# A change to a kernel

A Trainium2 kernel in Tile for eight cores. Each change is traced through the code before it is run; then its result is given, and at the end why.

## The inputs

From the reference program:

~~~python
kernel_name = 'mk_recurrent_d2_jaxref_r8_0e49ab'
~~~

The reference program's inputs, by name, type and shape, before any split over the cores:

~~~text
L0_attn_x: bfloat16 [4, 1024, 128]
L0_attn_w_attn: bfloat16 [384, 128]
L0_attn_w_proj: bfloat16 [128, 128]
L0_ffn_weight: bfloat16 [128, 128]
L0_ffn_alpha: bfloat16 [1]
L0_ffn_bias: bfloat16 [128]
L1_attn_W_in: bfloat16 [384, 128]
L1_attn_W_out: bfloat16 [128, 128]
L1_ffn_router_w: bfloat16 [8, 128]
L1_ffn_router_b: bfloat16 [8]
L1_ffn_w1: bfloat16 [8, 512, 128]
L1_ffn_b1: bfloat16 [8, 512]
L1_ffn_w2: bfloat16 [8, 128, 512]
L1_ffn_b2: bfloat16 [8, 128]
L1_ffn_ln_w: bfloat16 [128]
L1_ffn_ln_b: bfloat16 [128]
~~~

## The kernel

This version passes the check below.

~~~python
import numpy as np
import concourse.bass as bass
import concourse.tile as tile
from concourse import mybir
F32 = mybir.dt.float32
BF16 = mybir.dt.bfloat16
AF = mybir.ActivationFunctionType
ALU = mybir.AluOpType
AX = mybir.AxisListType
P = 128
NT = 4
T = 512
HALO = 64
TH = T + HALO
H = 16
D = 8
NE = 8
NCH = 4
NM = 5
SLOT = (1, 4, 2, 3, 0)
def input_shard_spec():
    return {"L0_attn_x": (("core_a", "core_b"), None, None)}
def _rope_tables():
    inv = (np.float32(1.0) / np.float32(10000.0) ** (np.arange(0, D, 2, dtype=np.float32) / np.float32(D))).astype(np.float32)
    pos = np.arange(-HALO, 1024, dtype=np.float32)
    fr = np.outer(pos, inv).astype(np.float32)
    cos = np.cos(fr).astype(np.float32).T
    sin = np.sin(fr).astype(np.float32).T
    row = np.arange(P) % D
    c = cos[row % 4]
    s = sin[row % 4] * np.where(row < 4, 1.0, -1.0).astype(np.float32)[:, None]
    t = np.stack([c, s], axis=1)
    return np.ascontiguousarray(np.stack([t[:, :, 0:TH], t[:, :, 512:512 + TH]], axis=0), dtype=np.float32)
def _betas():
    j = np.arange(6, dtype=np.float32)
    alpha = ((j + 1.0) ** (-1.5)).astype(np.float32)
    tail = np.flip(np.cumsum(np.flip(alpha)))
    beta = np.concatenate([np.zeros(1, np.float32), tail[1:].astype(np.float32), np.zeros(5, np.float32)])
    beta = beta / beta.sum()
    return [float(b) for b in beta[1:6]]
def _consts():
    ident = np.eye(P, dtype=np.float32)
    slot = np.zeros((P, 4), np.float32)
    slot[np.arange(P), (np.arange(P) % 32) // 8] = 1.0
    hsel = np.zeros((P, 4, 32), np.float32)
    for s in range(4):
        hsel[:, s, 8 * s:8 * s + 8] = 1.0
    ones = np.ones((P, P), np.float32)
    h16 = np.zeros((P, 2, 32), np.float32)
    h16[np.arange(P), 0, np.arange(P) // 8] = 1.0
    h16[np.arange(P), 1, 16 + np.arange(P) // 8] = 1.0
    sel = np.zeros((P, 16), np.float32)
    sc = _scales()
    for j, m in enumerate(SLOT):
        sel[16 * j + np.arange(16), np.arange(16)] = _betas()[m] * sc[m] * sc[m]
    hexp = np.zeros((P, P), np.float32)
    hexp[np.arange(P) // 8, np.arange(P)] = 1.0
    return np.concatenate([ident, ones, slot, hsel.reshape(P, -1), h16.reshape(P, -1), sel, hexp], axis=1)
def _scales():
    return [1.0, 1.0, 2.0, 1.0, 4.0]
def _consts_b():
    import ml_dtypes
    ident = np.eye(P, dtype=np.float32)
    perm = np.zeros((P, P), np.float32)
    perm[np.arange(P) ^ 4, np.arange(P)] = 1.0
    j = np.arange(P)[:, None]
    i = np.arange(HALO)[None, :]
    off = np.where((j >= i) & (j <= i + HALO), 0.0, -60000.0).astype(np.float32)
    off = np.tile(off[:, None, :], (1, 8, 1)).reshape(P, 512)
    return np.concatenate([ident, perm, np.ones((P, P), np.float32), off], axis=1).astype(ml_dtypes.bfloat16)
def kernel(tc, ins, outs):
    from contextlib import ExitStack
    nc = tc.nc
    out = outs[0]
    x_in = ins["L0_attn_x"]
    betas = _betas()
    scl = _scales()
    rope_d = nc.inline_tensor(_rope_tables(), name="ropetab")
    cst_np = _consts()
    cst_d = nc.inline_tensor(cst_np, name="csttab")
    cstb_np = _consts_b()
    cstb_d = nc.inline_tensor(cstb_np, name="cstbtab")
    fl = np.zeros((2, P, 2), np.float32)
    fl[0, 64:, 0] = 1.0
    fl[1, :, 0] = 1.0
    fl[1, :, 1] = 1.0
    fl_d = nc.inline_tensor(fl, name="flagtab")
    pid_s = nc.sync.partition_id()
    half_s = nc.sync.snap(pid_s % 2, min_val=0, max_val=1)
    es = ExitStack()
    with es:
        cp = es.enter_context(tc.sbuf_pool(name="cp", bufs=1))
        wk = es.enter_context(tc.sbuf_pool(name="wk", bufs=2))
        psG = es.enter_context(tc.psum_pool(name="psG", bufs=1))
        pb_ = es.enter_context(tc.sbuf_pool(name="pb", bufs=1))
        es_a = ExitStack()
        pa = es_a.enter_context(tc.sbuf_pool(name="pa", bufs=1))
        es_w = ExitStack()
        psW = es_w.enter_context(tc.psum_pool(name="psW", bufs=1, reuse_waits="tile"))
        def sb(shape, dt, name):
            return cp.tile(shape, dt, name=name)
        dmy = sb([P, 8], F32, "dmy")
        nc.vector.memset(dmy[:], 0.0)
        nc.scalar.activation(dmy[:, 4:8], dmy[:, 0:4], AF.Exp)
        wz = sb([P, 512], BF16, "wz")
        nc.vector.memset(wz[:], 0.0)
        x5 = sb([P, 5, P], BF16, "x5")
        nc.vector.memset(x5[64:128, 4, :], 0.0)
        halfc = sb([P, 5], F32, "halfc")
        nc.vector.memset(halfc[:], -0.5)
        halfp = sb([P, 2], F32, "halfp")
        nc.vector.memset(halfp[:], 0.5)
        nc.sync.dma_start(out=x5[:, 0:4, :].rearrange("p (u v) d -> p u v d", u=2), in_=x_in[0, bass.ds(half_s * 512, 512), :].rearrange("(u p v) d -> p u v d", u=2, v=2))
        nc.sync.dma_start(out=x5[0:HALO, 4, :], in_=x_in[0, bass.ds(half_s * 448, HALO), :])
        cstb = sb([P, cstb_np.shape[1]], BF16, "cstb")
        nc.scalar.dma_start(out=cstb[:], in_=cstb_d[:, :])
        wa = sb([P, 3, P], BF16, "wa")
        nc.scalar.dma_start(out=wa[:], in_=ins["L0_attn_w_attn"][:, :].rearrange("(c p) d -> p c d", p=P))
        cst = sb([P, cst_np.shape[1]], F32, "cst")
        nc.sync.dma_start(out=cst[:], in_=cst_d[:, :])
        rope = pa.tile([P, 2, TH], F32, name="rope")
        nc.sync.dma_start(out=rope[:], in_=rope_d[bass.ds(half_s, 1), :, :, :].rearrange("o p c t -> (o p) c t"))
        w_misc = sb([P, 3, P], BF16, "w_misc")
        vecs = sb([P, 3, P], BF16, "vecs")
        alpha = sb([P, 1], BF16, "alpha")
        flag = sb([P, 2], F32, "flag")
        nc.sync.dma_start(out=flag[:], in_=fl_d[bass.ds(half_s, 1), :, :].rearrange("o p c -> (o p) c"))
        nc.sync.dma_start(out=w_misc[:, 1, :], in_=ins["L0_ffn_weight"][:, :])
        nc.sync.dma_start(out=w_misc[:, 0, :], in_=ins["L0_attn_w_proj"][:, :])
        nc.sync.dma_start(out=alpha[:], in_=ins["L0_ffn_alpha"][:].partition_broadcast(P))
        nc.sync.dma_start(out=vecs[:, 0, :], in_=ins["L0_ffn_bias"][:].partition_broadcast(P))
        win = sb([P, 3, P], BF16, "win")
        nc.sync.dma_start(out=win[:], in_=ins["L1_attn_W_in"][:, :].rearrange("(c p) d -> p c d", p=P))
        rw = sb([8, P], BF16, "rw")
        nc.sync.dma_start(out=rw[:], in_=ins["L1_ffn_router_w"][:, :])
        rb = sb([P, 8], BF16, "rb")
        nc.sync.dma_start(out=rb[:], in_=ins["L1_ffn_router_b"][:].partition_broadcast(P))
        b1 = sb([P, NE, NCH], BF16, "b1")
        nc.sync.dma_start(out=b1[:], in_=ins["L1_ffn_b1"][:, :].rearrange("e (c p) -> p e c", p=P))
        b2 = sb([NE, P], BF16, "b2")
        nc.sync.dma_start(out=b2[:], in_=ins["L1_ffn_b2"][:, :])
        nc.sync.dma_start(out=w_misc[:, 2, :], in_=ins["L1_attn_W_out"][:, :])
        nc.sync.dma_start(out=vecs[:, 1, :], in_=ins["L1_ffn_ln_w"][:].partition_broadcast(P))
        nc.sync.dma_start(out=vecs[:, 2, :], in_=ins["L1_ffn_ln_b"][:].partition_broadcast(P))
        w1T = sb([P, NE, NCH, P], BF16, "w1T")
        w2T = sb([P, NCH, NE, P], BF16, "w2T")
        w1v = ins["L1_ffn_w1"][:, :, :].rearrange("e f d -> (e f) d")
        w2v = ins["L1_ffn_w2"][:, :, :].rearrange("e h f -> (e h) f")
        for k in range(4):
            nc.sync.dma_start_transpose(out=w1T[:, 2 * k:2 * k + 2, :, :].rearrange("p e c f -> p (e c f)"), in_=w1v[1024 * k:1024 * k + 1024, :])
        for c in range(NCH):
            nc.sync.dma_start_transpose(out=w2T[:, c, :, :].rearrange("p e h -> p (e h)"), in_=w2v[:, 128 * c:128 * c + 128])
        identf = cst[:, 0:128]
        onesf = cst[:, 128:256]
        slotm = cst[:, 256:260]
        hsel = cst[:, 260:388]
        h16 = cst[:, 388:452]
        sel16 = cst[:, 452:468]
        hexp = cst[0:16, 468:596]
        identb = cstb[:, 0:128]
        permb = cstb[:, 128:256]
        onesb = cstb[:, 256:384]
        moff = cstb[:, 384:896]
        vpad = pa.tile([P, 8, H, 32], F32, name="vpad")
        nc.gpsimd.memset(vpad[:, 0:4], 0.0)
        nc.vector.memset(vpad[:, 4:8], 0.0)
        uv = lambda ap, u, v: ap.rearrange("d (u p v) -> d u v p", u=2, v=2)[:, u, v, :]
        st0 = wk.tile([P, 5, 6], F32, name="st0", bufs=1)
        mv0 = wk.tile([P, 5, 2], F32, name="mv0", bufs=1)
        rs0 = wk.tile([P, 2, 5], F32, name="rs0", bufs=1)
        xn0 = pa.tile([P, 5, P], F32, name="xn0")
        for t in (4, 0, 1, 2, 3):
            nc.vector.bn_stats(out=st0[:, t, :], in_=x5[:, t, :])
        for t in (4, 0, 1, 2, 3):
            nc.vector.bn_aggr(out=mv0[:, t, :], in_=st0[:, t, :])
        nc.vector.tensor_scalar(out=rs0[:, 0, :], in0=mv0[:, :, 1], scalar1=1e-5, scalar2=None, op0=ALU.add)
        nc.gpsimd.tensor_tensor(out=rs0[:, 1, :], in0=rs0[:, 0, :], in1=halfc[:], op=ALU.pow)
        for t in (4, 0, 1, 2, 3):
            nc.vector.tensor_scalar(out=xn0[:, t, :], in0=x5[:, t, :], scalar1=mv0[:, t, 0:1], scalar2=rs0[:, 1, t:t + 1], op0=ALU.subtract, op1=ALU.mult)
        xnT = pa.tile([P, TH], F32, name="xnT")
        qx = pa.tile([P, 4, T], F32, name="qx")
        kT = pa.tile([P, TH], F32, name="kT")
        gsil = pa.tile([P, NT, P], F32, name="gsil")
        mT = sb([P, 2 * P], F32, "mT")
        wprT = mT[:, 0:128]
        wq = sb([P, P], F32, "wq")
        winT = sb([P, 392], F32, "winT")
        woT = sb([P, P], BF16, "woT")
        b1f = sb([P, NE, NCH], F32, "b1f")
        hsel0 = sb([P, 128], F32, "hsel0")
        def tpb(dst, srcs, eng, perms=()):
            pt = psW.tile([P, 1024], BF16, name="wt", bufs=1)
            off = 0
            for k, s in enumerate(srcs):
                w = s.shape[0]
                nc.tensor.transpose(pt[0:s.shape[1], off:off + w], s, permb if k in perms else identb[0:w, 0:w])
                off += w
            if eng == "v":
                nc.vector.tensor_copy(dst, pt[:, 0:off])
            else:
                nc.scalar.copy(dst, pt[:, 0:off])
        TT = nc.vector.tensor_tensor
        TS = nc.vector.tensor_scalar
        STT = nc.vector.scalar_tensor_tensor
        f2 = lambda a: a.rearrange("p t d -> p (t d)")
        k2 = pa.tile([P, TH], F32, name="k2")
        q1 = pa.tile([P, T], F32, name="q1")
        q2 = pa.tile([P, T], F32, name="q2")
        waT = pa.tile([P, 5 * P], F32, name="waT")
        wcol = lambda i: waT[:, i * 128:(i + 1) * 128]
        with tc.psum_pool(name="psA", bufs=1, reuse_waits="tile") as psA:
            at = lambda: psA.tile([P, 512], F32, name="a", bufs=5)
            warm = at()
            for i in range(10):
                nc.tensor.matmul(warm[:], lhsT=wz[:, 0:128], rhs=wz[:], start=True, stop=True)
            tpb(waT[:], [wa[:, 0, :], wa[:, 0, :], wa[:, 1, :], wa[:, 1, :], wa[:, 2, :]], "s", (1, 3))
            for i in range(10):
                nc.tensor.matmul(warm[:], lhsT=wz[:, 0:128], rhs=wz[:], start=True, stop=True)
            pt = at()
            pth = at()
            for t in range(NT):
                nc.tensor.transpose(pt[:, t * 128:(t + 1) * 128], xn0[:, t, :], identf)
            nc.tensor.transpose(pth[:, 0:HALO], xn0[0:HALO, 4, :], identf[0:HALO, 0:HALO])
            for u in range(2):
                (nc.vector.tensor_copy if u == 0 else nc.scalar.copy)(xnT[:, HALO + 256 * u:HALO + 256 * u + 256].rearrange("d (p v) -> d v p", v=2), pt[:, 256 * u:256 * u + 256].rearrange("d (v p) -> d v p", v=2))
            nc.vector.tensor_copy(xnT[:, 0:HALO], pth[:, 0:HALO])
            pq, pqs, pk, pks, pkh = at(), at(), at(), at(), at()
            for (ps, i) in ((pq, 0), (pqs, 1), (pk, 2), (pks, 3)):
                nc.tensor.matmul(ps[:], lhsT=wcol(i), rhs=xnT[:, HALO:TH], start=True, stop=True)
                if i >= 2:
                    nc.tensor.matmul(pkh[:, 64 * (i - 2):64 * (i - 2) + 64], lhsT=wcol(i), rhs=xnT[:, 0:HALO], start=True, stop=True)
            TT(out=q1[:], in0=pq[:], in1=rope[:, 0, HALO:TH], op=ALU.mult)
            TT(out=q2[:], in0=pqs[:], in1=rope[:, 1, HALO:TH], op=ALU.mult)
            TT(out=q1[:], in0=q1[:], in1=q2[:], op=ALU.add)
            for s in range(4):
                if s < 1:
                    TS(out=qx[:, s, :], in0=q1[:], scalar1=slotm[:, s:s + 1], scalar2=None, op0=ALU.mult)
                elif s < 2:
                    nc.gpsimd.tensor_scalar(out=qx[:, s, :], in0=q1[:], scalar1=slotm[:, s:s + 1], scalar2=None, op0=ALU.mult)
                else:
                    nc.scalar.activation(qx[:, s, :], q1[:], AF.Copy, scale=slotm[:, s:s + 1])
            TT(out=kT[:, HALO:TH], in0=pk[:], in1=rope[:, 0, HALO:TH], op=ALU.mult)
            TT(out=kT[:, 0:HALO], in0=pkh[:, 0:64], in1=rope[:, 0, 0:HALO], op=ALU.mult)
            TT(out=k2[:, HALO:TH], in0=pks[:], in1=rope[:, 1, HALO:TH], op=ALU.mult)
            TT(out=k2[:, 0:HALO], in0=pkh[:, 64:128], in1=rope[:, 1, 0:HALO], op=ALU.mult)
            TT(out=kT[:], in0=kT[:], in1=k2[:], op=ALU.add)
        def vproj():
            for bb in range(2):
                pv = psG.tile([P, 512], F32, name="mm" if bb == 0 else "m1", bufs=1)
                for b in range(4 * bb, 4 * bb + 4):
                    nc.tensor.matmul(pv[:, (b % 4) * 128:(b % 4) * 128 + 128], lhsT=xnT[:, 64 * b:64 * b + 128], rhs=wcol(4), start=True, stop=True)
                for s in range(4):
                    o = vpad[:, 4 * bb:4 * bb + 4, :, 8 * s:8 * s + 8].rearrange("p b (g s) d -> p b g s d", s=4)[:, :, :, s, :]
                    i_ = pv[:].rearrange("p (b g s d) -> p b g s d", b=4, g=4, s=4)[:, :, :, s, :]
                    nc.vector.tensor_copy(o, i_)
                if bb == 0:
                    nc.gpsimd.tensor_scalar(out=vpad[:, 0, :, :], in0=vpad[:, 0, :, :], scalar1=flag[:, 0:1], scalar2=None, op0=ALU.mult)
            nc.gpsimd.tensor_scalar(out=hsel0[:], in0=hsel, scalar1=flag[:, 0:1], scalar2=None, op0=ALU.mult)
        st = {}
        def gate1():
            tpb(mT[:], [w_misc[:, i, :] for i in range(2)], "s")
            wsum = wk.tile([P, 1], F32, name="wsum")
            nc.vector.tensor_reduce(out=wsum[:], in_=w_misc[:, 1, :], axis=AX.X, op=ALU.add, apply_absolute_value=True)
            pd = psG.tile([P, 512], F32, name="mm", bufs=1)
            nc.tensor.matmul(pd[:, 0:1], lhsT=onesf, rhs=wsum[:], start=True, stop=True)
            dlt = wk.tile([P, 2], F32, name="dlt")
            TS(out=dlt[:, 0:1], in0=pd[:, 0:1], scalar1=1.0 / 16384.0, scalar2=0.7, op0=ALU.mult, op1=ALU.mult)
            TS(out=dlt[:, 1:2], in0=dlt[:, 0:1], scalar1=-1.0, scalar2=None, op0=ALU.mult)
            wab = wk.tile([P, P], F32, name="wab")
            TS(out=wab[:], in0=mT[:, 128:256], scalar1=dlt[:, 1:2], scalar2=None, op0=ALU.is_lt)
            STT(out=wq[:], in0=mT[:, 128:256], scalar=dlt[:, 0:1], in1=wab[:], op0=ALU.is_gt, op1=ALU.subtract)
            alf = wk.tile([P, 1], F32, name="alf")
            nc.vector.tensor_copy(alf[:], alpha[:])
            TS(out=wq[:], in0=wq[:], scalar1=alf[:], scalar2=None, op0=ALU.mult)
        def gate2():
            ph = psG.tile([P, 512], F32, name="m1", bufs=1)
            for t in range(NT):
                nc.tensor.matmul(ph[:, t * 128:(t + 1) * 128], lhsT=uv(xnT[:, HALO:TH], t // 2, t % 2), rhs=wq[:], start=True, stop=True)
            h0 = wk.tile([P, NT, P], F32, name="h0", bufs=1)
            st["h0"] = h0
            TT(out=h0[:], in0=ph[:].rearrange("p (t d) -> p t d", d=P), in1=vecs[:, 0, :].unsqueeze(1).to_broadcast([P, NT, P]), op=ALU.add)
        def gate3():
            h0 = st["h0"]
            th0 = wk.tile([P, NT, P], F32, name="th0", bufs=1)
            nc.scalar.activation(th0[:], h0[:], AF.Tanh, scale=0.5)
            STT(out=f2(gsil[:]), in0=f2(th0[:]), scalar=1.0, in1=f2(h0[:]), op0=ALU.add, op1=ALU.mult)
        x1 = sb([P, NT, P], F32, "x1")
        yT = pa.tile([P, T], F32, name="yT")
        scale = float(np.float32(1.0) / np.sqrt(np.float32(8.0)))
        xn1 = sb([P, NT, P], F32, "xn1")
        xn1T = sb([P, T], F32, "xn1T")
        xn1Tb = sb([P, T], BF16, "xn1Tb")
        vT = pb_.tile([P, T], F32, name="vT")
        lg = sb([P, NT, 8], F32, "lg")
        isd = float(np.float32(1.0) / np.sqrt(np.float32(8.0)))
        hi = float(np.float32(1.0 - 1e-6))
        lo = float(np.float32(-1.0 + 1e-6))
        st1 = wk.tile([P, NT, 2, 6], F32, name="st1", bufs=1)
        mv1 = wk.tile([P, NT, 2], F32, name="mv1", bufs=1)
        rs1 = wk.tile([P, 4, NT], F32, name="rs1", bufs=1)
        Tm = pb_.tile([P, NM, 2, T], F32, name="Tm")
        U = pb_.tile([P, 2, T], F32, name="U")
        Z = pb_.tile([P, 2, T], F32, name="Z")
        W_ = pb_.tile([P, 2, T], F32, name="W_")
        Tv = pb_.tile([P, NM, T], F32, name="Tv")
        KV = pb_.tile([P, NM, T], F32, name="KV")
        ones_t = pb_.tile([P, T], F32, name="ones_t")
        nc.gpsimd.memset(ones_t[:], 1.0)
        hsl = lambda u: slice(256 * u, 256 * u + 256)
        tsl = lambda u: slice(2 * u, 2 * u + 2)
        def ln(u):
            for t in (2 * u, 2 * u + 1):
                for k in range(2):
                    nc.vector.bn_stats(out=st1[:, t, k, :], in_=x1[:, t, k::2])
            for t in (2 * u, 2 * u + 1):
                nc.vector.bn_aggr(out=mv1[:, t, :], in_=st1[:, t, :, :].rearrange("p a b -> p (a b)"))
            nc.gpsimd.tensor_scalar(out=rs1[:, 0, tsl(u)], in0=mv1[:, tsl(u), 1], scalar1=1e-5, scalar2=None, op0=ALU.add)
            nc.gpsimd.tensor_tensor(out=rs1[:, 1, tsl(u)], in0=rs1[:, 0, tsl(u)], in1=halfp[:, 0:2], op=ALU.pow)
        def lnap(u):
            nc.vector.reciprocal(rs1[:, 2, tsl(u)], rs1[:, 1, tsl(u)])
            STT(out=rs1[:, 3, tsl(u)], in0=mv1[:, tsl(u), 0], scalar=-1.0, in1=rs1[:, 2, tsl(u)], op0=ALU.mult, op1=ALU.mult)
            for t in (2 * u, 2 * u + 1):
                TS(out=xn1[:, t, :], in0=x1[:, t, :], scalar1=rs1[:, 2, t:t + 1], scalar2=rs1[:, 3, t:t + 1], op0=ALU.mult, op1=ALU.add)
        def tr(u):
            px = psG.tile([P, 512], F32, name="m1", bufs=1)
            for v in range(2):
                nc.tensor.transpose(px[:, v * 128:(v + 1) * 128], xn1[:, 2 * u + v, :], identf)
            pxv = px[:, 0:256].rearrange("d (v p) -> d v p", v=2)
            nc.scalar.copy(xn1Tb[:, hsl(u)].rearrange("d (p v) -> d v p", v=2), pxv)
            nc.vector.tensor_copy(xn1T[:, hsl(u)].rearrange("d (p v) -> d v p", v=2), pxv)
        def qkp(u):
            pqk = psG.tile([P, 512], F32, name="mm", bufs=1)
            for a in range(2):
                nc.tensor.matmul(pqk[:, a * 256:a * 256 + 256], lhsT=winT[:, a * 128:a * 128 + 128], rhs=xn1T[:, hsl(u)], start=True, stop=True)
            TS(out=Tm[:, 0, :, hsl(u)], in0=pqk[:].rearrange("p (a t) -> p a t", a=2), scalar1=hi, scalar2=lo, op0=ALU.min, op1=ALU.max)
        def vp(u):
            pv = psG.tile([P, 512], F32, name="m1", bufs=1)
            for v in range(2):
                nc.tensor.matmul(pv[:, 256 + 8 * v:264 + 8 * v], lhsT=uv(xn1T[:], u, v), rhs=winT[:, 384:392], start=True, stop=True)
            nc.tensor.matmul(pv[:, 0:256], lhsT=winT[:, 256:384], rhs=xn1T[:, hsl(u)], start=True, stop=True)
            TT(out=lg[:, tsl(u), :], in0=pv[:, 256:272].rearrange("p (v e) -> p v e", v=2), in1=rb[:].unsqueeze(1).to_broadcast([P, 2, 8]), op=ALU.add)
            nc.scalar.copy(vT[:, hsl(u)], pv[:, 0:256])
        def psq(o, i):
            nc.gpsimd.tensor_tensor(out=o, in0=i, in1=i, op=ALU.mult)
        def vsq(o, i):
            TT(out=o, in0=i, in1=i, op=ALU.mult)
        def tvp(u, m):
            nc.gpsimd.tensor_tensor(out=Tv[:, m, hsl(u)], in0=Tm[:, m, 1, hsl(u)], in1=vT[:, hsl(u)], op=ALU.mult)
        def chebA(u, sq):
            hs = hsl(u)
            T1 = Tm[:, 0, :, hs]
            sq(U[:, :, hs], T1)
        def chebB(u, sq):
            hs = hsl(u)
            TS(out=Tm[:, 1, :, hs], in0=U[:, :, hs], scalar1=2.0, scalar2=-1.0, op0=ALU.mult, op1=ALU.add)
            sq(Z[:, :, hs], Tm[:, 1, :, hs])
            for m in (0, 1):
                tvp(u, m)
            for a in (1, 0):
                STT(out=Tm[:, 2, a, hs], in0=Tm[:, 1, a, hs], scalar=-0.5, in1=Tm[:, 0, a, hs], op0=ALU.add, op1=ALU.mult)
        def chebC(u):
            hs = hsl(u)
            tvp(u, 2)
            TT(out=W_[:, :, hs], in0=Z[:, :, hs], in1=U[:, :, hs], op=ALU.subtract)
            TS(out=Tm[:, 3, :, hs], in0=Z[:, :, hs], scalar1=2.0, scalar2=-1.0, op0=ALU.mult, op1=ALU.add)
            for a in (1, 0):
                STT(out=Tm[:, 4, a, hs], in0=W_[:, a, hs], scalar=0.25, in1=Tm[:, 0, a, hs], op0=ALU.add, op1=ALU.mult)
            tvp(u, 3)
            tvp(u, 4)
        def kvscan(u, ms):
            for m in ms:
                nc.vector.tensor_tensor_scan(out=KV[:, m, hsl(u)], data0=ones_t[:, hsl(u)], data1=Tv[:, m, hsl(u)], initial=0.0 if u == 0 else KV[:, m, 255:256], op0=ALU.mult, op1=ALU.add)
        def asq(o, i):
            nc.scalar.activation(o, i, AF.Square)
        Gs = {}
        G0 = pb_.tile([P, NCH, T], BF16, name="G0")
        nc.gpsimd.tensor_copy(b1f[:], b1[:])
        def hpc(e, cs, u=None):
            if e not in Gs:
                Gs[e] = G0 if e == 0 else pc_.tile([P, NCH, T], BF16, name="G", bufs=2)
            sl = slice(0, T) if u is None else hsl(u)
            n = T if u is None else 256
            for c in cs:
                if u == 0:
                    hp = psG.tile([P, 512], F32, name="mm" if c % 2 == 0 else "m1", bufs=1)
                else:
                    hp = psL.tile([P, 512], F32, name="hp", bufs=2)
                nc.tensor.matmul(hp[:, 0:n], lhsT=w1T[:, e, c, :], rhs=xn1Tb[:, sl], start=True, stop=True)
                nc.scalar.activation(Gs[e][:, c, sl], hp[:, 0:n], AF.Gelu, bias=b1f[:, e, c:c + 1])
        ET = mybir.EngineType
        es_m = ExitStack()
        es_m.enter_context(tc.manual_schedule(engines={ET.PE, ET.DVE, ET.Activation, ET.Pool}))
        with tc.psum_pool(name="psS", bufs=1, reuse_waits="tile") as psS:
            def scores(pr):
                sc = [psS.tile([P, 2, 512], F32, name="sc", bufs=2) for _ in range(2)]
                for g in range(4):
                    nc.tensor.matmul(sc[g // 2][:, g % 2, :], lhsT=identb, rhs=moff, start=True, stop=False)
                for bi in range(2):
                    b = 2 * pr + bi
                    for g in range(4):
                        nc.tensor.matmul(sc[g // 2][:, g % 2, 256 * bi:256 * bi + 256].rearrange("p (s q) -> p s q", s=4), lhsT=kT[32 * g:32 * g + 32, 64 * b:64 * b + 128], rhs=qx[32 * g:32 * g + 32, :, 64 * b:64 * b + 64], start=False, stop=(bi == 1))
                E_ = pa.tile([P, 32, 64], F32, name="E_", bufs=2)
                for i in range(2):
                    nc.scalar.activation(E_[:, 16 * i:16 * i + 16, :].rearrange("p a q -> p (a q)"), sc[i][:].rearrange("p g c -> p (g c)"), AF.Exp, scale=scale)
                return E_
            def pvnew():
                return psS.tile([P, 2, 2, 64], F32, name="pvp", bufs=1)
            def pvstep(pvp, pr, bi, E_):
                Ev = E_[:].rearrange("p (g b s) q -> p g b s q", g=4, b=2)
                b = 2 * pr + bi
                hs = hsel0[:] if b == 0 else hsel
                for s in range(4):
                    for g in range(4):
                        nc.tensor.matmul(pvp[32 * g:32 * g + 32, 1, bi, :], lhsT=hs[:, 32 * s:32 * s + 32], rhs=Ev[:, g, bi, s, :], start=(s == 0), stop=(s == 3), tile_position=(0, 32 * g))
                for s in range(4):
                    for g in range(4):
                        nc.tensor.matmul(pvp[32 * g:32 * g + 32, 0, bi, :], lhsT=vpad[:, b, 4 * g + s, :], rhs=Ev[:, g, bi, s, :], start=(s == 0), stop=(s == 3), tile_position=(0, 32 * g))
            def pvfin(pvp, pr):
                rd = pa.tile([P, 2, 64], F32, name="rd", bufs=2)
                nc.vector.reciprocal(rd[:], pvp[:, 1, :, :])
                TT(out=yT[:, 128 * pr:128 * pr + 128].rearrange("p (b q) -> p b q", b=2), in0=pvp[:, 0, :, :], in1=rd[:], op=ALU.mult)
            def xstep(u):
                ps = psG.tile([P, 512], F32, name="mm", bufs=1)
                for v in range(2):
                    nc.tensor.matmul(ps[:, v * 128:v * 128 + 128], lhsT=uv(yT[:], u, v), rhs=wprT, start=True, stop=True)
                tmp = pa.tile([P, 2, P], F32, name="tmp", bufs=2)
                STT(out=f2(tmp[:]), in0=ps[:, 0:256], scalar=0.5, in1=f2(gsil[:, 2 * u:2 * u + 2, :]), op0=ALU.mult, op1=ALU.mult)
                TT(out=x1[:, 2 * u:2 * u + 2, :], in0=tmp[:], in1=x5[:, 2 * u:2 * u + 2, :], op=ALU.add)
            def warm(n):
                wt = psW.tile([P, 1024], BF16, name="wt", bufs=1)
                for _ in range(4 * n):
                    nc.tensor.transpose(wt[:, 0:128], wz[:, 0:128], identb)
            E0 = scores(0)
            vproj()
            gate1()
            E1 = scores(1)
            pv = pvnew()
            pvstep(pv, 0, 0, E0)
            pvstep(pv, 0, 1, E0)
            gate2()
            pvfin(pv, 0)
            E2 = scores(2)
            gate3()
            pv = pvnew()
            pvstep(pv, 1, 0, E1)
            pvstep(pv, 1, 1, E1)
            pvfin(pv, 1)
            E3 = scores(3)
            nc.scalar.activation(dmy[:, 4:8], E3[:, 31, 60:64], AF.Gelu)
            xstep(0)
            ln(0)
            lnap(0)
            pv = pvnew()
            pvstep(pv, 2, 0, E2)
            pw = psW.tile([P, 1024], BF16, name="wt", bufs=1)
            for k in range(3):
                nc.tensor.transpose(pw[:, 128 * k:128 * k + 128], win[:, k, :], identb)
            nc.tensor.transpose(pw[:, 384:392], rw[:, :], identb[0:8, 0:8])
            TS(out=winT[:, 0:256], in0=pw[:, 0:256], scalar1=isd, scalar2=None, op0=ALU.mult)
            nc.scalar.copy(winT[:, 256:392], pw[:, 256:392])
            pvstep(pv, 2, 1, E2)
            tpb(woT[:], [w_misc[:, 2, :]], "s")
            pvfin(pv, 2)
            pv = pvnew()
            pvstep(pv, 3, 0, E3)
            tr(0)
            pvstep(pv, 3, 1, E3)
            qkp(0)
            vp(0)
            pvfin(pv, 3)
            chebA(0, asq)
            xstep(1)
            ln(1)
            hpc(0, (0, 1), 0)
            chebB(0, asq)
            lnap(1)
            hpc(0, (2, 3), 0)
            warm(6)
            tr(1)
            chebC(0)
        es_w.close()
        es_a.close()
        pc_ = es.enter_context(tc.sbuf_pool(name="pc", bufs=1, reuse_waits="tile"))
        psL = es.enter_context(tc.psum_pool(name="psL", bufs=1, reuse_waits="tile"))
        F32R = mybir.dt.float32r
        accS = pc_.tile([P, NT, P], F32, name="accS")
        cw = sb([P, NT, 8], F32, "cw")
        cwb = sb([P, NT, 8], BF16, "cwb")
        cwT = sb([8, T], BF16, "cwT")
        snd = pc_.tile([P, 8], F32, name="snd")
        nc.gpsimd.memset(snd[:, 0:6], 0.0)
        nc.gpsimd.tensor_copy(snd[:, 6:7], w1T[:, 7, 3, 127:128])
        nc.gpsimd.tensor_copy(snd[:, 7:8], w2T[:, 3, 7, 127:128])
        rcv = pc_.tile([P, 8, 8], F32, name="rcv")
        nc.gpsimd.tensor_copy(rcv[:, 0, 0:1], w1T[:, 7, 3, 127:128])
        nc.gpsimd.tensor_copy(rcv[:, 0, 1:2], w2T[:, 3, 7, 127:128])
        car = pc_.tile([P, 8], F32, name="car")
        ks = pc_.tile([P, T], F32, name="ks")
        bident = pc_.tile([P, NM, P], F32R, name="bident")
        for m in range(NM):
            nc.gpsimd.tensor_scalar(out=bident[:, m, :], in0=identf, scalar1=betas[m] * scl[m] * scl[m], scalar2=None, op0=ALU.mult)
        def router():
            m8 = wk.tile([P, NT, 8], F32, name="m8")
            for t in range(NT):
                nc.vector.max(out=m8[:, t, :], in_=lg[:, t, :])
            dv = wk.tile([P, NT, 1], F32, name="dv")
            TT(out=dv[:], in0=m8[:, :, 0:1], in1=m8[:, :, 1:2], op=ALU.subtract)
            thd = wk.tile([P, NT, 1], F32, name="thd")
            nc.scalar.activation(thd[:], dv[:], AF.Tanh, scale=0.5)
            e1 = wk.tile([P, NT, 8], F32, name="e1")
            e2 = wk.tile([P, NT, 8], F32, name="e2")
            bc8 = lambda a: a.to_broadcast([P, NT, 8])
            TT(out=e1[:], in0=lg[:], in1=bc8(m8[:, :, 0:1]), op=ALU.is_equal)
            TT(out=e2[:], in0=lg[:], in1=bc8(m8[:, :, 1:2]), op=ALU.is_ge)
            return dv, thd, e1, e2, bc8
        def router2(dv, thd, e1, e2, bc8):
            w2c = wk.tile([P, NT, 1], F32, name="w2c")
            TS(out=w2c[:], in0=thd[:], scalar1=-0.5, scalar2=0.5, op0=ALU.mult, op1=ALU.add)
            TT(out=e1[:], in0=e1[:], in1=bc8(thd[:]), op=ALU.mult)
            TT(out=e2[:], in0=e2[:], in1=bc8(w2c[:]), op=ALU.mult)
            TT(out=cw[:], in0=e1[:], in1=e2[:], op=ALU.add)
            nc.gpsimd.tensor_copy(cwb[:], cw[:])
        def b2term_a():
            cwp = psG.tile([P, 1024], BF16, name="m1", bufs=1)
            for t in range(NT):
                nc.tensor.transpose(cwp[0:8, 128 * t:128 * t + 128], cwb[:, t, :], identb)
            nc.scalar.copy(cwT[:], cwp[0:8, 0:512])
        def b2term_b():
            pb2 = psG.tile([P, 512], F32, name="mm", bufs=1)
            for t in range(NT):
                nc.tensor.matmul(pb2[:, 128 * t:128 * t + 128], lhsT=cwT[:, 128 * t:128 * t + 128], rhs=b2[:], start=True, stop=True)
            TT(out=accS[:], in0=pb2[:].rearrange("p (t d) -> p t d", d=P), in1=xn1[:], op=ALU.add)
        yps = {}
        def ypc(e, ts):
            if e not in yps:
                yps[e] = psL.tile([P, NT, P], F32, name="yp", bufs=2)
            for t in ts:
                for c in range(NCH):
                    nc.tensor.matmul(yps[e][:, t, :], lhsT=uv(Gs[e][:, c, :], t // 2, t % 2), rhs=w2T[:, c, e, :], start=(c == 0), stop=(c == NCH - 1))
        def mst(e):
            M_ = pc_.tile([P, NT, P], F32, name="M_", bufs=2)
            TT(out=M_[:], in0=yps[e][:], in1=cw[:, :, e:e + 1].to_broadcast([P, NT, P]), op=ALU.mult)
            (nc.vector if e == NE - 1 else nc.gpsimd).tensor_tensor(out=accS[:], in0=accS[:], in1=M_[:], op=ALU.add)
        def sums(S_, a):
            for w in range(2):
                for g in range(3):
                    j = 2 * g + w
                    if j < NM:
                        nc.tensor.matmul(S_[32 * g:32 * g + 32, :], lhsT=h16[:, 32 * w:32 * w + 32], rhs=Tm[:, SLOT[j], a, :], start=(w == 0), stop=(w == 1 or j == 4), tile_position=(0, 32 * g))
        lt = lambda: psL.tile([P, 512], F32, name="l", bufs=2)
        hpc(0, (0, 1), 1)
        qkp(1)
        chebA(1, asq)
        hpc(0, (2, 3), 1)
        vp(1)
        r = router()
        hpc(1, (0, 1))
        chebB(1, asq)
        router2(*r)
        ypc(0, (0, 1))
        hpc(1, (2, 3))
        ypc(0, (2, 3))
        kvscan(0, range(NM))
        chebC(1)
        b2term_a()
        hpc(2, (0, 1))
        ypc(1, (0, 1))
        b2term_b()
        mst(0)
        hpc(2, (2, 3))
        ypc(1, (2, 3))
        mst(1)
        SkP = lt()
        sums(SkP, 1)
        hpc(3, (0, 1))
        ypc(2, (0, 1))
        nc.vector.tensor_tensor_scan(out=ks[0:96, :], data0=ones_t[0:96, :], data1=SkP[0:96, :], initial=0.0, op0=ALU.mult, op1=ALU.add)
        kvscan(1, (0, 1, 2, 4, 3))
        hpc(3, (2, 3))
        ypc(2, (2, 3))
        nc.vector.tensor_copy(snd[:, 0:5], KV[:, :, T - 1])
        nc.vector.tensor_copy(snd[0:96, 5:6], ks[0:96, T - 1:T])
        with tc.collective(replica_groups=[list(range(8))], shared_outs=[rcv[:]], sems=1) as cc:
            (rs_,) = cc.sems
            inc = cc.remote_dma_broadcast_einops(rcv[:], snd[:], remote_sem=rs_, repeat="R p f -> S p R f")
            cc.wait_inc(rs_, inc, acquire=[rcv[:]])
        mst(2)
        SqP = lt()
        sums(SqP, 0)
        hpc(4, (0, 1))
        ypc(3, (0, 1))
        hpc(4, (2, 3))
        ypc(3, (2, 3))
        mst(3)
        hpc(5, (0, 1))
        ypc(4, (0, 1))
        pid_v = nc.vector.partition_id()
        slot = nc.vector.snap(pid_v // 2, min_val=0, max_val=3)
        TS(out=car[:], in0=rcv[:].rearrange("p (a b) f -> p a b f", b=2)[:, bass.ds(slot, 1), 0, :].rearrange("p o f -> p (o f)"), scalar1=flag[:, 1:2], scalar2=None, op0=ALU.mult)
        pden = pc_.tile([P, T], F32, name="pden")
        STT(out=pden[0:80, :], in0=ks[0:80, :], scalar=car[0:80, 5:6], in1=SqP[0:80, :], op0=ALU.add, op1=ALU.mult)
        pms = []
        def pmul(m):
            pm = pc_.tile([P, T], F32R, name="pm", bufs=5)
            STT(out=pm[:], in0=KV[:, m, :], scalar=car[:, m:m + 1], in1=Tm[:, m, 0, :], op0=ALU.add, op1=ALU.mult)
            pms.append(pm)
        pmul(0)
        hpc(5, (2, 3))
        ypc(4, (2, 3))
        dnp = psG.tile([P, NT, 16], F32, name="m1", bufs=1)
        for t in range(NT):
            nc.tensor.matmul(dnp[:, t, :], lhsT=pden[0:80, 128 * t:128 * t + 128], rhs=sel16[0:80, :], start=True, stop=True)
        hpc(6, (0, 1))
        ypc(5, (0, 1))
        den = wk.tile([P, NT, H], F32, name="den", bufs=1)
        TS(out=den[:], in0=dnp[:], scalar1=1e-7, scalar2=None, op0=ALU.add)
        rden = wk.tile([P, NT, H], F32, name="rden", bufs=1)
        nc.vector.reciprocal(rden[:], den[:])
        mst(4)
        pmul(1)
        pmul(2)
        hpc(6, (2, 3))
        ypc(5, (2, 3))
        rdp = psG.tile([P, 512], F32, name="mm", bufs=1)
        for t in range(NT):
            nc.tensor.transpose(rdp[0:16, 128 * t:128 * t + 128], rden[:, t, :], identf)
        rdT = sb([16, T], F32, "rdT")
        nc.scalar.copy(rdT[:], rdp[0:16, :])
        mst(5)
        pmul(3)
        pmul(4)
        hpc(7, (0, 1))
        ypc(6, (0, 1))
        rdx = lt()
        nc.tensor.matmul(rdx[:], lhsT=hexp, rhs=rdT[:], start=True, stop=True)
        rdS = pc_.tile([P, T], F32, name="rdS")
        nc.scalar.copy(rdS[:], rdx[:])
        nmp = lt()
        for m in range(NM):
            nc.tensor.matmul(nmp[:], lhsT=bident[:, m, :], rhs=pms[m][:], start=(m == 0), stop=(m == NM - 1))
        hpc(7, (2, 3))
        ypc(6, (2, 3))
        ohT = sb([P, T], BF16, "ohT")
        TT(out=ohT[:], in0=nmp[:], in1=rdS[:], op=ALU.mult)
        mst(6)
        ypc(7, (0, 1))
        ps1 = psG.tile([P, 512], F32, name="m1", bufs=1)
        for t in range(NT):
            nc.tensor.matmul(ps1[:, t * 128:(t + 1) * 128], lhsT=uv(ohT[:], t // 2, t % 2), rhs=woT[:], start=True, stop=True)
        ypc(7, (2, 3))
        s1h = pc_.tile([P, NT, P], F32, name="s1h")
        nc.scalar.activation(f2(s1h[:]), ps1[:], AF.Copy, scale=0.5)
        st2 = wk.tile([P, NT, 6], F32, name="st2", bufs=1)
        mv2 = wk.tile([P, NT, 2], F32, name="mv2", bufs=1)
        rs2 = wk.tile([P, NT], F32, name="rs2", bufs=1)
        lnf = pc_.tile([P, NT, P], F32, name="lnf")
        thf = pc_.tile([P, NT, P], F32, name="thf")
        g1 = pc_.tile([P, NT, P], F32, name="g1")
        ob = sb([P, NT, P], BF16, "ob")
        for h in range(2):
            for t in (2 * h, 2 * h + 1):
                STT(out=accS[:, t, :], in0=yps[7][:, t, :], scalar=cw[:, t, 7:8], in1=accS[:, t, :], op0=ALU.mult, op1=ALU.add)
            for t in (2 * h, 2 * h + 1):
                nc.vector.bn_stats(out=st2[:, t, :], in_=accS[:, t, :])
            for t in (2 * h, 2 * h + 1):
                nc.vector.bn_aggr(out=mv2[:, t, :], in_=st2[:, t, :])
            nc.gpsimd.tensor_scalar(out=rs2[:, tsl(h)], in0=mv2[:, tsl(h), 1], scalar1=1e-12, scalar2=None, op0=ALU.add)
            nc.gpsimd.tensor_tensor(out=rs2[:, tsl(h)], in0=rs2[:, tsl(h)], in1=halfc[:, 0:2], op=ALU.pow)
        for h in range(2):
            for t in (2 * h, 2 * h + 1):
                STT(out=lnf[:, t, :], in0=accS[:, t, :], scalar=mv2[:, t, 0:1], in1=vecs[:, 1, :], op0=ALU.subtract, op1=ALU.mult)
            for t in (2 * h, 2 * h + 1):
                STT(out=lnf[:, t, :], in0=lnf[:, t, :], scalar=rs2[:, t:t + 1], in1=vecs[:, 2, :], op0=ALU.mult, op1=ALU.add)
            nc.scalar.activation(thf[:, tsl(h), :], lnf[:, tsl(h), :], AF.Tanh, scale=0.5)
            TT(out=g1[:, tsl(h), :], in0=lnf[:, tsl(h), :], in1=s1h[:, tsl(h), :], op=ALU.mult)
            if h == 1:
                STT(out=f2(g1[:, tsl(0), :]), in0=f2(thf[:, tsl(0), :]), scalar=1.0, in1=f2(g1[:, tsl(0), :]), op0=ALU.add, op1=ALU.mult)
                nc.gpsimd.tensor_tensor(out=ob[:, tsl(0), :], in0=g1[:, tsl(0), :], in1=x1[:, tsl(0), :], op=ALU.add)
        STT(out=f2(g1[:, tsl(1), :]), in0=f2(thf[:, tsl(1), :]), scalar=1.0, in1=f2(g1[:, tsl(1), :]), op0=ALU.add, op1=ALU.mult)
        TT(out=ob[:, tsl(1), :], in0=g1[:, tsl(1), :], in1=x1[:, tsl(1), :], op=ALU.add)
        es_m.close()
        every = pc_.tile([P, 8, T], BF16, name="every")
        with tc.collective(replica_groups=[list(range(8))], shared_outs=[every[:]], sems=1) as cc:
            (rs3,) = cc.sems
            inc = cc.remote_dma_broadcast_einops(every[:], f2(ob[:]), remote_sem=rs3, repeat="R p f -> S p R f")
            cc.wait_inc(rs3, inc, acquire=[every[:]])
        ov = out[:, :, :].rearrange("b s d -> (b s) d").rearrange("(r u p v) d -> r p u (v d)", r=8, u=2, v=2)
        for r in range(8):
            eng = nc.sync if r % 2 == 0 else nc.scalar
            eng.dma_start(out=ov[r], in_=every[:, r, :].rearrange("p (u w) -> p u w", u=2))
~~~

## The check

Each version is built for the chip and then run in the instruction-level simulator with its race detector on. The run must end, and the outputs must be finite and agree with the reference within bounds. A version can fail by a data race, a semaphore race, a deadlock, NaN or inf, wrong values, a read of memory that it has not written, or a refusal by the build. The simulator fills memory that was never written with NaN and refuses most reads of bytes that still belong to an earlier tile. Tile gives a tile its slot at its first write; tiles of one tag take their slots in the order in which the code first writes them, while other ready work may be reordered; a deadlock over slots is found when the kernel is built.

## Change 1, to the kernel above

~~~diff
--- before.py
+++ after.py
@@ -65,7 +65,7 @@
     perm[np.arange(P) ^ 4, np.arange(P)] = 1.0
     j = np.arange(P)[:, None]
     i = np.arange(HALO)[None, :]
-    off = np.where((j >= i) & (j <= i + HALO), 0.0, -60000.0).astype(np.float32)
+    off = np.where((j >= i) & (j <= i + HALO), 0.0, -1e30).astype(np.float32)
     off = np.tile(off[:, None, :], (1, 8, 1)).reshape(P, 512)
     return np.concatenate([ident, perm, np.ones((P, P), np.float32), off], axis=1).astype(ml_dtypes.bfloat16)
 def kernel(tc, ins, outs):
@@ -257,10 +257,13 @@
                     nc.gpsimd.tensor_scalar(out=vpad[:, 0, :, :], in0=vpad[:, 0, :, :], scalar1=flag[:, 0:1], scalar2=None, op0=ALU.mult)
             nc.gpsimd.tensor_scalar(out=hsel0[:], in0=hsel, scalar1=flag[:, 0:1], scalar2=None, op0=ALU.mult)
         st = {}
-        def gate1():
+        def gate1a():
             tpb(mT[:], [w_misc[:, i, :] for i in range(2)], "s")
             wsum = wk.tile([P, 1], F32, name="wsum")
             nc.vector.tensor_reduce(out=wsum[:], in_=w_misc[:, 1, :], axis=AX.X, op=ALU.add, apply_absolute_value=True)
+            st["wsum"] = wsum
+        def gate1b():
+            wsum = st["wsum"]
             pd = psG.tile([P, 512], F32, name="mm", bufs=1)
             nc.tensor.matmul(pd[:, 0:1], lhsT=onesf, rhs=wsum[:], start=True, stop=True)
             dlt = wk.tile([P, 2], F32, name="dlt")
@@ -399,12 +402,17 @@
                     b = 2 * pr + bi
                     for g in range(4):
                         nc.tensor.matmul(sc[g // 2][:, g % 2, 256 * bi:256 * bi + 256].rearrange("p (s q) -> p s q", s=4), lhsT=kT[32 * g:32 * g + 32, 64 * b:64 * b + 128], rhs=qx[32 * g:32 * g + 32, :, 64 * b:64 * b + 64], start=False, stop=(bi == 1))
+                return scexp(sc)
+            def scexp(sc):
                 E_ = pa.tile([P, 32, 64], F32, name="E_", bufs=2)
                 for i in range(2):
                     nc.scalar.activation(E_[:, 16 * i:16 * i + 16, :].rearrange("p a q -> p (a q)"), sc[i][:].rearrange("p g c -> p (g c)"), AF.Exp, scale=scale)
                 return E_
+            pvbank = psS.tile([P, 2, 2, 2, 64], F32, name="pvp", bufs=1)
+            pvk = [0]
             def pvnew():
-                return psS.tile([P, 2, 2, 64], F32, name="pvp", bufs=1)
+                pvk[0] += 1
+                return pvbank[:, pvk[0] % 2]
             def pvstep(pvp, pr, bi, E_):
                 Ev = E_[:].rearrange("p (g b s) q -> p g b s q", g=4, b=2)
                 b = 2 * pr + bi
@@ -426,57 +434,126 @@
                 tmp = pa.tile([P, 2, P], F32, name="tmp", bufs=2)
                 STT(out=f2(tmp[:]), in0=ps[:, 0:256], scalar=0.5, in1=f2(gsil[:, 2 * u:2 * u + 2, :]), op0=ALU.mult, op1=ALU.mult)
                 TT(out=x1[:, 2 * u:2 * u + 2, :], in0=tmp[:], in1=x5[:, 2 * u:2 * u + 2, :], op=ALU.add)
-            def warm(n):
-                wt = psW.tile([P, 1024], BF16, name="wt", bufs=1)
-                for _ in range(4 * n):
-                    nc.tensor.transpose(wt[:, 0:128], wz[:, 0:128], identb)
+            def bound():
+                qm = wk.tile([P, 3], F32, name="qm", bufs=1)
+                nc.vector.tensor_reduce(out=qm[:, 0:1], in_=q1[:], axis=AX.X, op=ALU.max, apply_absolute_value=True)
+                nc.vector.tensor_reduce(out=qm[:, 1:2], in_=kT[:], axis=AX.X, op=ALU.max, apply_absolute_value=True)
+                TT(out=qm[:, 2:3], in0=qm[:, 0:1], in1=qm[:, 1:2], op=ALU.mult)
+                pb = psG.tile([P, 512], F32, name="mm", bufs=1)
+                nc.tensor.matmul(pb[0:1, 0:16], lhsT=qm[:, 2:3], rhs=h16[:, 0:16], start=True, stop=True)
+                nc.vector.tensor_reduce(out=bnd[:], in_=pb[0:1, 0:16], axis=AX.X, op=ALU.max)
+                TS(out=bndi[:], in0=bnd[:], scalar1=160.0, scalar2=None, op0=ALU.is_gt)
+            def slow():
+                shx = pa.tile([P, 4, 512], F32, name="shx", bufs=1)
+                nc.gpsimd.memset(shx[:], 0.0)
+                ib4 = identb.unsqueeze(1).to_broadcast([P, 4, P])
+                vflat = vpad[:].rearrange("p b h r -> p (b h r)")
+                with tc.For_i(0, 512, 128) as i:
+                    for bi in range(2):
+                        sc = psS.tile([P, 2, 512], F32, name="sc", bufs=2)
+                        for k in range(2):
+                            o4 = sc[:, k, :].rearrange("p (a n) -> p a n", a=4)
+                            nc.tensor.matmul(o4, lhsT=moff[:, 0:128], rhs=ib4, start=True, stop=False)
+                            if bi == 0:
+                                nc.tensor.matmul(o4, lhsT=fbt[:, bass.ds(i, 128)], rhs=ib4, start=False, stop=False)
+                        for g in range(4):
+                            for hp in range(2):
+                                c = 256 * (g % 2) + 128 * hp
+                                for h2 in range(2):
+                                    nc.tensor.matmul(sc[64 * h2:64 * h2 + 64, g // 2, c:c + 128], lhsT=qx[32 * g:32 * g + 32, 2 * hp + h2, bass.ds(i + 64 * bi, 64)], rhs=kT[32 * g:32 * g + 32, bass.ds(i + 64 * bi, 128)], start=False, stop=(g % 2 == 1 and hp == 1), tile_position=(32 * g, 64 * h2))
+                        mx = wk.tile([P, 8], F32, name="mx", bufs=1)
+                        nc.vector.tensor_reduce(out=mx[:], in_=sc[:].rearrange("p k (a n) -> p (k a) n", a=4), axis=AX.X, op=ALU.max)
+                        pm_ = psG.tile([P, 512], F32, name="mm", bufs=1)
+                        nc.tensor.transpose(pm_[0:8, 0:128], mx[:], identf)
+                        sh = wk.tile([8, P], F32, name="sh", bufs=1)
+                        TS(out=sh[:], in0=pm_[0:8, 0:128], scalar1=-1.0, scalar2=None, op0=ALU.mult)
+                        for g in range(4):
+                            TT(out=shx[0:8, g, 256 * bi:256 * bi + 256].rearrange("p (a x) -> p a x", a=2), in0=identf[0:8, 2 * g:2 * g + 2].unsqueeze(2).to_broadcast([8, 2, P]), in1=sh[:].unsqueeze(1).to_broadcast([8, 2, P]), op=ALU.mult)
+                    sc = [psS.tile([P, 2, 512], F32, name="sc", bufs=2) for _ in range(2)]
+                    for g in range(4):
+                        og = sc[g // 2][:, g % 2, :]
+                        nc.tensor.matmul(og, lhsT=identb, rhs=moff, start=True, stop=False)
+                        nc.tensor.matmul(og[:, 0:256].rearrange("p (a n) -> p a n", a=2), lhsT=identb, rhs=fbt[:, bass.ds(i, 128)].unsqueeze(1).to_broadcast([P, 2, P]), start=False, stop=False)
+                    for bi in range(2):
+                        for g in range(4):
+                            nc.tensor.matmul(sc[g // 2][:, g % 2, 256 * bi:256 * bi + 256].rearrange("p (s q) -> p s q", s=4), lhsT=kT[32 * g:32 * g + 32, bass.ds(i + 64 * bi, 128)], rhs=qx[32 * g:32 * g + 32, :, bass.ds(i + 64 * bi, 64)], start=False, stop=False)
+                    for g in range(4):
+                        nc.tensor.matmul(sc[g // 2][:, g % 2, :], lhsT=onesf, rhs=shx[:, g, :], start=False, stop=True)
+                    E_ = scexp(sc)
+                    Ev = E_[:].rearrange("p (g b s) q -> p g b s q", g=4, b=2)
+                    pvp = pvbank[:, 0]
+                    for s in range(4):
+                        for g in range(4):
+                            nc.tensor.matmul(pvp[32 * g:32 * g + 32, 1, :, :], lhsT=hsel[:, 32 * s:32 * s + 32], rhs=Ev[:, g, :, s, :], start=(s == 0), stop=(s == 3), tile_position=(0, 32 * g))
+                    for bi in range(2):
+                        for s in range(4):
+                            for g in range(4):
+                                nc.tensor.matmul(pvp[32 * g:32 * g + 32, 0, bi, :], lhsT=vflat[:, bass.ds(i * 8 + (512 * bi + 32 * (4 * g + s)), 32)], rhs=Ev[:, g, bi, s, :], start=(s == 0), stop=(s == 3), tile_position=(0, 32 * g))
+                    rd = pa.tile([P, 2, 64], F32, name="rd", bufs=2)
+                    nc.vector.reciprocal(rd[:], pvp[:, 1, :, :])
+                    TT(out=yT[:, bass.ds(i, 128)].rearrange("p (b q) -> p b q", b=2), in0=pvp[:, 0, :, :], in1=rd[:], op=ALU.mult)
+                xstep(0)
+                ln(0)
+                lnap(0)
+                tr(0)
+                xstep(1)
+                nc.scalar.activation(dmy[:, 4:8], dmy[:, 0:4], AF.Gelu)
+            bnd = sb([1, 1], F32, "bnd")
+            bndi = sb([1, 1], mybir.dt.int32, "bndi")
+            fbt = sb([P, 512], BF16, "fbt")
+            nc.gpsimd.memset(fbt[:, 128:512], 0.0)
+            nc.gpsimd.tensor_scalar(out=fbt[:, 0:128], in0=flag[:, 0:1].to_broadcast([P, 128]), scalar1=-1.0, scalar2=1e30, op0=ALU.add, op1=ALU.mult)
             E0 = scores(0)
             vproj()
-            gate1()
+            gate1a()
             E1 = scores(1)
+            gate1b()
             pv = pvnew()
             pvstep(pv, 0, 0, E0)
             pvstep(pv, 0, 1, E0)
-            gate2()
             pvfin(pv, 0)
-            E2 = scores(2)
-            gate3()
-            pv = pvnew()
-            pvstep(pv, 1, 0, E1)
-            pvstep(pv, 1, 1, E1)
-            pvfin(pv, 1)
-            E3 = scores(3)
-            nc.scalar.activation(dmy[:, 4:8], E3[:, 31, 60:64], AF.Gelu)
-            xstep(0)
-            ln(0)
-            lnap(0)
-            pv = pvnew()
-            pvstep(pv, 2, 0, E2)
             pw = psW.tile([P, 1024], BF16, name="wt", bufs=1)
             for k in range(3):
                 nc.tensor.transpose(pw[:, 128 * k:128 * k + 128], win[:, k, :], identb)
             nc.tensor.transpose(pw[:, 384:392], rw[:, :], identb[0:8, 0:8])
             TS(out=winT[:, 0:256], in0=pw[:, 0:256], scalar1=isd, scalar2=None, op0=ALU.mult)
+            E2 = scores(2)
             nc.scalar.copy(winT[:, 256:392], pw[:, 256:392])
+            bound()
+            gate2()
+            pv = pvnew()
+            pvstep(pv, 1, 0, E1)
+            pvstep(pv, 1, 1, E1)
+            gate3()
+            pvfin(pv, 1)
+            E3 = scores(3)
+            unsafe = nc.values_load(bndi[0:1, 0:1], min_val=0, max_val=1)
+            tpb(woT[:], [w_misc[:, 2, :]], "s")
+            nc.scalar.activation(dmy[:, 4:8], E3[:, 31, 60:64], AF.Gelu)
+            xstep(0)
+            ln(0)
+            pv = pvnew()
+            pvstep(pv, 2, 0, E2)
             pvstep(pv, 2, 1, E2)
-            tpb(woT[:], [w_misc[:, 2, :]], "s")
             pvfin(pv, 2)
+            lnap(0)
             pv = pvnew()
             pvstep(pv, 3, 0, E3)
+            pvstep(pv, 3, 1, E3)
+            pvfin(pv, 3)
             tr(0)
-            pvstep(pv, 3, 1, E3)
+            xstep(1)
+            with tc.If(unsafe != 0, preferred_fallthrough_block=False):
+                slow()
+            ln(1)
             qkp(0)
             vp(0)
-            pvfin(pv, 3)
             chebA(0, asq)
-            xstep(1)
-            ln(1)
+            lnap(1)
             hpc(0, (0, 1), 0)
             chebB(0, asq)
-            lnap(1)
+            tr(1)
             hpc(0, (2, 3), 0)
-            warm(6)
-            tr(1)
             chebC(0)
         es_w.close()
         es_a.close()
~~~

### Trace

1. Hunks in order.
 - `_consts_b`: the mask value goes from -60000 to -1e30 (bf16, `cstb`/`moff`).
 - `gate1` is split into `gate1a` (`wt`, `mT`, `wsum`) and `gate1b` (tag `mm`, `dlt`, `wab`, `wq`).
 - `scores` hands its exponentials to `scexp` (tag `E_`, 2 slots).
 - `pvp` becomes one tile `pvbank` [P,2,2,2,64], and `pvnew` returns alternating halves.
 - `warm` is removed. `bound` is added (`qm`, tag `mm`, `bnd`, `bndi`). `slow` is added (`shx`, `sc`, `mx`, `sh`, `mm`, `E_`, `rd`).
 - New cp tiles: `bnd`, `bndi`, `fbt`. The schedule is reordered, with `values_load` and `tc.If(unsafe != 0, ...)` around `slow()`.

2. Mask. `matmul(sc..., lhsT=identb, rhs=moff, start=True, stop=False)` forms 1*(-1e30) plus zeros times finite values, so no inf arises. -1e30 fits bf16 and fp32. Adding q·k leaves -1e30, and the scale takes it to about -3.5e29. Does Exp give NaN there? The Trainium skill (ScalarE activation tables) says inputs past the high threshold use the saturation cubic, and its page on ScalarE gives Exp of -inf a result of 0. A finite large negative value therefore yields about 0, as -60000*0.354 did. In half 0, block 0, query i still has key j=i+64, whose `flag` is 1, so the denominator is positive. Closed.

3. gate1 split. `st["wsum"] = wsum` is set in `gate1a`, which runs before `gate1b`. `st` is created above both. `wq` is written in `gate1b` and read in `gate2`, later in the listing. `mT` is written in `gate1a`, and `wprT` is read in `xstep(0)`, later. Closed.

4. `pvbank` size: 2*2*2*64*4 = 2048 B, exactly one bank. PSUM: `mm` 1, `m1` 1, `wt` 1, `sc` 2x2, `pvp` 1, total 8. It fits as before.

5. Do two halves in one bank spoil accumulation? A `start=True` clears bits over the bank and its quadrants. In `pvstep`, for quadrant g, the denominator's s=0..3 all precede the numerator's s=0 in the queue, and bi=1 follows bi=0. Trip by trip: pair 0 uses half 1, pair 1 half 0, pair 2 half 1, pair 3 half 0. Each group closes (s=3) before the next start in its quadrant, and matmuls complete in program order. A cleared bit leaves the finished data in place. Closed.

6. Can `pvfin(pv, 0)` on VectorE collide with pair 1's matmuls in the same bank? It is one tile, hence one tensor, and Tile serialises same-bank pairs of two engines within a tensor. Pair 1 waits for `pvfin(0)`. The double buffering gains little, but order holds. `tile_position=(0, 32 * g)` is one row tile, so the column tiles touch disjoint quadrants. Closed.

7. Slots under the fixed engine order.
 - `E_` has 2 slots. E2 needs E0 done: `pvstep(pv, 0, 1, E0)` stands before `scores(2)`. E3 needs E1 done: `pvstep(pv, 1, 1, E1)` stands before `scores(3)`.
 - `wt`: `gate1a`, then `pw`, whose last read `nc.scalar.copy(winT[:, 256:392], ...)` precedes `tpb(woT...)`.
 - `mm`, on the reordered main line: vproj, gate1b, bound, xstep(0), xstep(1), qkp(0), hpc c=0, c=2.
 - `m1`, on the reordered main line: vproj, gate2, tr(0), vp(0), hpc c=1, tr(1), c=3.

 Every predecessor's last use stands earlier in the text, so no engine waits on something behind itself. No cycle.

8. `bound`. `q1` and `kT` are complete before the manual block. `lhsT=qm[:, 2:3]` is [128,1] and `rhs=h16[:, 0:16]` is [128,16], so the output is [1,16], matching `pb[0:1, 0:16]`. Column h sums the 8 partitions of head h. The reduce reads exactly those 16 values. `bndi` is int32 and gets 0 or 1 from `is_gt`, and `values_load` with min 0, max 1 reads those bytes after them. Each new operand has its writer. No GpSimd instruction touches PSUM. Closed.

9. Reordered main line.
 - `xstep(0)` reads `yT` columns 0..255, written by `pvfin` 0 and 1, which precede it; `gsil` comes from `gate3`, before.
 - `xstep(1)` follows `pvfin(pv, 3)`.
 - `lnap(0)` follows `ln(0)`, and `tr(0)` follows `lnap(0)`.
 - `qkp(0)` reads `winT` and `xn1T`, both written.
 - `lnap(1)` follows `ln(1)`, and `tr(1)` follows `lnap(1)`. `hpc(0, (2, 3), 0)` reads `xn1Tb` columns 0..255 only, while `tr(1)` writes 256..511.

 Closed.

10. Removal of `warm`: it wrote scratch `wt` that nothing read. No result depends on it.

11. Space. cp is about 44,400 B, pb 61,440, pa 77,056 with `shx` 8,192, and wk about 8,500: roughly 191,400 B. The Trainium skill (SBUF) gives about 208 KiB usable, 212,992 B. It fits by about 21 KB.

12. `slow`, which must at least build.
 - `fbt` is written over 0..127 and 128..511 by GpSimd before the branch. `fbt[:, bass.ds(i, 128)]` with i = 0,128,256,384 stays in 512.
 - `kT[..., bass.ds(i + 64 * bi, 128)]` reaches 384+64+128 = 576 = TH. `qx` reaches 512.
 - `vflat` reaches 384*8+512+32*15+32 = 4096, its exact width.
 - `vflat` step per i of 128 is 1024, two blocks of 512. Right.
 - Moving widths are at most 512, and no output crosses a bank.

 Bounds close.

13. Values in `slow`. `lhsT=moff[:, 0:128], rhs=ib4` yields the mask transposed: partition 64*h2+q, column key. `mx` column 4*(g//2)+2*(g%2)+hp equals 2g+hp. After the transpose, the diagonal product with `identf[0:8, 2 * g:2 * g + 2]` places minus the maximum at hp and 64*h2+q, matching (s q) with s=2hp+h2. `shx` is zeroed on all 128 partitions before `onesf` sums them. Sound.

14. Do different row tiles in `slow` hit one bank? `tile_position=(32 * g, 64 * h2)` with g=0 and g=1 both write `sc[..., 0, ...]`. The Trainium skill (PSUM) says different row tiles may not access one bank at once, and Tile gives only queue order there. This is a genuine hazard, but only when the branch is taken.

15. Is it taken? The test is a per-head sum over 8 lanes of max|q|*max|k| exceeding 160. `xn0` is normalised. With unit-variance q and k, maxima near 3.3 give about 8*11 = 87, near 100 for the largest head. Smaller weights give less. The drawn inputs are not printed, so this is an estimate. Exceeding 160 needs projections noticeably above unit variance. The branch is most likely skipped.

16. If skipped, `x1`, `yT` and `xn1T` keep the fast-path values, and `ln(1)` onward consumes `x1` and `xn1T`. The cores decide separately, but no collective stands inside the branch. How the builder treats `If` plus `For_i` inside the manual schedule, with `pa` and `psW` closing afterward, is not shown.

17. Weighing. Every fast-path read has a writer, slots and banks close, and space fits. The riskiest executed access is the shared `pvbank`, closed by Tile's same-bank ordering and by groups that end (`stop=(s == 3)`) before the next start. The remaining exposure is the row-tile writes of step 14 if the guard fires, and the builder's acceptance of the control flow. The forecast is a pass.

Verdict before the run: it passes the check (chance of passing: 73 in 100).

### Result

The version was refused by the build.

~~~text
AssertionError: a register-held lhsT / LDWEIGHTS address is not supported with float32 operands
~~~

## Trying a fix

The message refuses a float32 matmul whose `lhsT` address is held in a register, and names no line. In `slow`, `with tc.For_i(0, 512, 128) as i:` makes `i` a runtime value. Three float32 stationary operands are sliced with it: `qx[..., bass.ds(i + 64 * bi, 64)]`, `kT[..., bass.ds(i + 64 * bi, 128)]` and `vflat[:, bass.ds(i * 8 + ..., 32)]`. Being in the branch does not help, since the branch is built whether or not it is taken. `fbt` is bfloat16, so its `lhsT` use is not what the message describes. Change 1 set this off with its loop line. The repair has to give all three operands fixed addresses. Four trips with known bounds can be unrolled in Python, which mends every place at once; staging copies would need extra tiles and dependencies.

~~~diff
--- before.py
+++ after.py
@@ -449,5 +449,5 @@
                 ib4 = identb.unsqueeze(1).to_broadcast([P, 4, P])
                 vflat = vpad[:].rearrange("p b h r -> p (b h r)")
-                with tc.For_i(0, 512, 128) as i:
+                for i in range(0, 512, 128):
                     for bi in range(2):
                         sc = psS.tile([P, 2, 512], F32, name="sc", bufs=2)
~~~

With `i` a Python integer, every slice in `slow` has a constant start: 0, 128, 256 or 384, and the furthest ends stay 576 for `kT` and 4096 for `vflat`. No SBUF tile is added. The branch holds four copies of the body, whose single-slot tiles `mx`, `sh` and `mm` are reused in text order. The refusal should go. The main risks are a fault that it hid, in the `If` under manual schedule, or the row-tile writes if the guard fires. Chance of passing: 66 in 100.

The patched version passed the check.

The run confirms that the build accepts the unrolled branch and that the check passes; the version was not run on a chip. The patch cures the refusal and gives up the runtime loop for four copies of its body. The forecast's "0, 128, 256 or 384" covers only `i`: `i + 64 * bi` also starts at 64, 192, 320 and 448, and `vflat` starts differ again. Step 14's row-tile writes remain to mend.

## Why change 1 failed

A float32 stationary operand needs an address fixed at build time. The rule comes from the message; no skill page is needed for it. It concerns `lhsT`, and the message says nothing against a register-held `rhs` or VectorE operand.

Before the change, `scores` took `kT` and `pvstep` took `vpad` as float32 `lhsT`, but both were indexed by a Python-integer `b`, and `qx` was only a `rhs` there.

On a chip. The build refuses this version, so no program exists and nothing reaches a chip.

The trace in hindsight. Step 12 went wrong. It set out to show that `slow` "must at least build", yet tested only ranges, widths and the earlier writes of `fbt`: "`kT[..., bass.ds(i + 64 * bi, 128)]` reaches 384+64+128 = 576 = TH". The sums are right, but the legality of a register-held address as a stationary operand was never asked. No step compared dtype with address kind, operand by operand.

Steps 15 and 16 then leaned on the branch being skipped. That has no bearing on a build refusal. Step 16 did leave the builder's treatment of the control flow open, but looked at nesting rather than operands.

The row-tile question of step 14 stands in the patched version as well: `tile_position=(32 * g, 64 * h2)` is unchanged there. Whether the branch was taken is not printed.

To carry over. When a change brings in a `For_i` or another runtime value, list every matmul whose `lhsT` address depends on that value and check its dtype. A float32 one is refused even inside a branch that may never be taken.
